# A change to a kernel

A Trainium2 kernel in raw Bass. Each change is traced through the code before it is run; then its result is given, and at the end why.

## The inputs

From the reference program:

~~~python
kernel_name = 'mk_decoder_preln_d2_seqx_r8_0bf1c4'
~~~

The reference program's inputs, by name, type and shape:

~~~text
x: float32 [2, 512, 128]
ctx_1024: float32 [2, 77, 128]
L0_attn_Wq: float32 [128, 128]
L0_attn_Wk: float32 [128, 128]
L0_attn_Wv: float32 [128, 256]
L0_attn_Wg: float32 [128, 256]
L0_attn_gk_w1: float32 [128, 16]
L0_attn_gk_w2: float32 [16, 128]
L0_attn_gk_b: float32 [128]
L0_attn_Wo: float32 [256, 128]
L0_attn_rms_w: float32 [64]
L0_xattn_in_proj_weight: float32 [384, 128]
L0_xattn_in_proj_bias: float32 [384]
L0_xattn_out_w: float32 [128, 128]
L0_xattn_out_b: float32 [128]
L0_ffn_ln1_weight: float32 [128]
L0_ffn_ln1_bias: float32 [128]
L0_ffn_ln2_weight: float32 [128]
L0_ffn_ln2_bias: float32 [128]
L0_ffn_qkv_weight: float32 [192, 128]
L0_ffn_proj_weight: float32 [128, 128]
L0_ffn_router_weight: float32 [8, 128]
L0_ffn_moe_w1: float32 [8, 128, 256]
L0_ffn_moe_w2: float32 [8, 256, 128]
L1_attn_wq: float32 [128, 1024]
L1_attn_wk: float32 [128, 1024]
L1_attn_wv: float32 [128, 1024]
L1_attn_wo: float32 [1024, 128]
L1_attn_rel_bias: float32 [32, 16]
L1_xattn_w_sim: float32 [384]
L1_xattn_b_sim: float32 [1]
L1_xattn_W_qv: float32 [512, 128]
L1_xattn_b_qv: float32 [128]
L1_ffn_W_in: float32 [128, 512]
L1_ffn_b_in: float32 [512]
L1_ffn_W_out: float32 [512, 128]
L1_ffn_b_out: float32 [128]
~~~

## The kernel

This version passes the check below. Parts that the changes do not touch are left out, as marked.

~~~python
from contextlib import ExitStack
import numpy as np
# ... lines 3 to 8 stand in the diff
P = 128
NT = 8
NG = 2
TG = 4
TOK = NT * P
S = TG * P
# ... lines 15 to 19 left out
NC = TOK // CH
CB = S // CH
XH, XD, XS = 16, 8, 77
XN = XH * XS
XBANKS = ((0, 6), (6, 11), (11, 16))
NE, FF = 8, 256
# ... lines 26 to 37 stand in the diff
def offsets(parts):
    at, out = 0, {}
    for name, width in parts:
        out[name] = at
        at += width
    return out, at
ROW, NROW = offsets([("rms", GV), ("bv", P), ("out_b", P), ("b_qv", P), ("b_out", P), ("b_sim", 1)])
WA, NWA = offsets([("q", P), ("k", P), ("gk1", LR), ("vg", 2 * DV), ("o", 2 * P)])
WB, NWB = offsets([("in", 3 * P), ("out", P), ("ctxT", NG * XS), ("qkv", 192), ("proj", P), ("router", NE), ("qv", 4 * P)])
WC, NWC = offsets([("inT", F1), ("out", F1)])
CS, NCS = offsets([("ident", P), ("bd", DV), ("causal", CH), ("head16", XH), ("before", NE * NE)])
def build(nc, x, cols, rows, wa, gk2, wb, wc, ctx_rows, cst, onehot, rel_bias, w1, w2, twq, twk, twv, two, out, stages=6):
# ... lines 50 to 57 stand in the diff
        colp = sb("colp", [P, len(COLS)])
        rowp = sb("rowp", [P, NROW])
        wA = sb("wA", [P, NWA])
# ... lines 61 to 68 left out
        ones = sb("ones", [P, P])
# ... lines 70 to 74 left out
        X = sb("X", [P, NT, P])
# ... lines 76 to 78 left out
        YT = sb("YT", [P, TOK])
# ... lines 80 to 85 left out
        VX = sb("VX", [XS, NG, XH, XD + 1])
        w1s = [sb(f"w1s{u}", [P, FF]) for u in range(2)]
        w2s = [sb(f"w2s{u}", [P, 2, P]) for u in range(2)]
# ... lines 89 to 98 stand in the diff
            H1 = gla("H1", [LR, TOK])
            U = gla("U", [P, TOK])
            LA = gla("LA", [P, TOK])
            reset = gla("reset", [P, TOK])
            G = gla("G", [P, TOK])
            GC = gla("GC", [P, TOK])
            dG = gla("dG", [P, NC])
            E0 = gla("E0", [P, TOK])
# ... lines 107 to 127 left out
        with ExitStack() as held:
            def moe(name, shape):
                return held.enter_context(nc.sbuf_tensor(name, shape, F32))
# ... lines 131 to 143 left out
            ATT = moe("ATT", [P, TOK])
# ... lines 145 to 147 left out
            gs = moe("gs", [P, NT])
            cmpg = moe("cmpg", [P, NT, NE, NE])
            cmpe = moe("cmpe", [P, NT, NE, NE])
# ... lines 151 to 166 stand in the diff
        M = sb("M", [P, NT])
        AS = sb("AS", [P, TG, XS])
        asum = sb("asum", [P, TG])
        arec = sb("arec", [P, TG])
        AST = sb("AST", [XS, S])
        HQ = sb("HQ", [P, TOK])
        HP = sb("HP", [P, TOK])
# ... lines 174 to 190 left out
        ZT = sb("ZT", [P, TOK])
        HT = sb("HT", [P, FB, TOK])
        names = """ld_x ld_a ld_b ld_c ld_bias_in st_bias dve_c act_c pool_c konst_ready
            ln_var ln_rstd ln_y ln_tp ln_yt x_done
            qk_mm h1_mm h1_ready gl_mm u_ready l_ready g_ready e_ready kp_ready qs_ready kp_tp kpt_ready vg_mm vg_ready
            a_mm am_ready kv_mm st_ready o_mm ob_ready sq_ready ss_ready sr_ready og_ready ot_mm ot_ready go_mm
# ... lines 197 to 203 stand in the diff
        block = stack.enter_context(nc.Block())
        @block.sync
        def _(sp):
            xr = x.rearrange("(t p) d -> p t d", p=P)
            for g in range(NG):
                sp.dma_start(X[:, TG * g:TG * g + TG, :], xr[:, TG * g:TG * g + TG, :]).then_inc(sm["ld_x"], 16)
            sp.dma_start(cs[:, :], cst).then_inc(sm["ld_a"], 16)
            sp.dma_start(wA[:, :], wa).then_inc(sm["ld_a"], 16)
            sp.dma_start(wG2[:, :], gk2).then_inc(sm["ld_a"], 16)
            sp.dma_start(colp[:, :], cols).then_inc(sm["ld_a"], 16)
            sp.dma_start(rowp[:, :], bass.AP(tensor=rows.tensor, offset=rows.offset, ap=[[0, P], [1, NROW]])).then_inc(sm["ld_a"], 16)
            sp.dma_start(oh[:, :], onehot).then_inc(sm["ld_bias_in"], 16)
            sp.dma_start(relb[:, :], rel_bias).then_inc(sm["ld_bias_in"], 16)
            sp.dma_start(wB[:, :], wb).then_inc(sm["ld_b"], 16)
            sp.dma_start(ctxr[:, :, :], ctx_rows.rearrange("b s d -> s b d")).then_inc(sm["ld_b"], 16)
            sp.dma_start(wC[:, :], wc).then_inc(sm["ld_c"], 16)
            sp.wait_ge(sm["bias_ready"], 1)
            sp.dma_start(bias_dram, biasr[:, :].rearrange("h (o c) -> h o c", o=1).to_broadcast([TH, P, NREL])).then_inc(sm["st_bias"], 16)
            sp.wait_ge(sm["st_bias"], 16)
            sp.wait_ge(sm["x_done"], 2)
            sp.dma_start(band[:, :, :], bass.AP(tensor=bias_dram.tensor, offset=P - 1, ap=[[NREL - 1, P], [P * NREL, TH], [1, BAND]])).then_inc(sm["ld_band"], 16)
            if stages > 2:
                def expert(e, u):
                    sp.dma_start(w1s[u][:, :], w1[bass.ds(e, 1), :, :].rearrange("e p f -> p (e f)")).then_inc(sm[f"ew{u}"], 16)
                    sp.dma_start(w2s[u][:, :, :], w2[bass.ds(e, 1), :, :].rearrange("e (c p) d -> p (e c) d", p=P)).then_inc(sm[f"ew{u}"], 16)
                for u in range(2):
                    expert(u, u)
                with sp.Fori(1, NE // 2) as i:
                    for u in range(2):
                        sp.wait_ge(sm["hid_mm"], (i * 2 + u) * 4 - 4)
                        sp.wait_ge(sm["eo_mm"], (i * 2 + u) * 2 - 2)
                        expert(i * 2 + u, u)
            if stages > 3:
                def pair_qkv(pair, u):
# ... lines 238 to 255 stand in the diff
                sp.dma_start(outr[:, TG * g:TG * g + TG, :], X[:, TG * g:TG * g + TG, :]).then_inc(sm["ld_out"], 16)
            sp.wait_ge(sm["ld_b"], 32)
            sp.wait_ge(sm["ld_c"], 16)
            sp.wait_ge(sm["ld_band"], 16)
            sp.wait_ge(sm["ld_out"], 16 * NG)
        @block.gpsimd
        def _(pool):
# ... lines 263 to 267 left out
            gp = nc.gpsimd
            gp.memset(konst[:, 0:1], EPS).then_inc(sm["konst_ready"], 1)
            gp.memset(konst[:, 1:2], 1.0).then_inc(sm["konst_ready"], 1)
            gp.memset(reset[:, :], 1.0).then_inc(sm["konst_ready"], 1)
            pool.wait_ge(sm["konst_ready"], 3)
# ... lines 273 to 280 stand in the diff
                pool.wait_ge(sm["qs_ready"], g + 1)
                for h in range(GH):
                    r = slice(GK * h, GK * h + GK)
                    link(gp.tensor_copy(QX[r, TG * g:TG * g + TG, h, :], QS[r, S * g:S * g + S].rearrange("p (t c) -> p t c", c=P)))
            pool.wait_ge(sm["ld_a"], 80)
            for g in range(NG):
# ... lines 287 to 289 left out
                gp.tensor_tensor(v, v, rms, ALU.mult).then_inc(sm["sg_ready"], 1)
            for g in range(NG):
                pool.wait_ge(sm["ob_ready"], TG * g + TG)
                t = slice(TG * g, TG * g + TG)
                gp.tensor_tensor(SQ[:, t, :], OB[:, t, :], OB[:, t, :], ALU.mult).then_inc(sm["sq_ready"], 1)
            if stages > 1:
                pool.wait_ge(sm["kb_ready"], 1)
                for b in range(NG):
                    k = KB[:, b * XS:b * XS + XS].rearrange("p (o s) -> p o s", o=1).to_broadcast([P, XH, XS])
                    m = cs[:, CS["head16"]:CS["head16"] + XH].rearrange("p (h o) -> p h o", o=1).to_broadcast([P, XH, XS])
                    gp.tensor_tensor(KX[:, b, :, :], k, m, ALU.mult).then_inc(sm["kx_ready"], 1)
                for g in range(NG):
                    t = slice(TG * g, TG * g + TG)
                    pool.wait_ge(sm["x_done"], 2 + g - 1)
                    b = row("out_b").rearrange("p (o d) -> p o d", o=1).to_broadcast([P, TG, P])
                    gp.tensor_tensor(XB[:, t, :], X[:, t, :], b, ALU.add).then_inc(sm["xb_ready"], 1)
            if stages > 2:
                for t in range(TG):
# ... lines 308 to 310 left out
                    gp.tensor_copy(a, v).then_inc(sm["at_pool"], 1)
                for g in range(NG):
                    t = slice(TG * g, TG * g + TG)
                    pool.wait_ge(sm["h2_ready"], g + 1)
                    gp.tensor_tensor(X[:, t, :], X[:, t, :], H2[:, t, :], ALU.add).then_inc(sm["xh_ready"], 1)
            if stages > 3:
                def strips(pair, u):
                    for h in range(2):
                        src = band[:, bass.ds(pair * 2 + h, 1), :].rearrange("p o c -> p (o c)")
                        side = (STRIP - BAND) // 2
                        gp.tensor_copy(strip[u][:, h, side:side + BAND], src)
                        gp.tensor_copy(strip[u][:, h, 0:side], src[:, 0:1].to_broadcast([P, side]))
                        ins = gp.tensor_copy(strip[u][:, h, side + BAND:STRIP], src[:, BAND - 1:BAND].to_broadcast([P, side]))
                    ins.then_inc(sm[f"strip{u}"], 1)
                pool.wait_ge(sm["ld_band"], 16)
                for u in range(2):
# ... lines 327 to 333 stand in the diff
                    t = slice(TG * g, TG * g + TG)
                    pool.wait_ge(sm["x_done"], 8 + g - 1)
                    b = row("b_qv").rearrange("p (o d) -> p o d", o=1).to_broadcast([P, TG, P])
                    gp.tensor_tensor(XB[:, t, :], X[:, t, :], b, ALU.add).then_inc(sm["xb_ready"], 1)
            if stages > 5:
                for g in range(NG):
                    t = slice(TG * g, TG * g + TG)
                    pool.wait_ge(sm["x_done"], 10 + g - 1)
                    b = row("b_out").rearrange("p (o d) -> p o d", o=1).to_broadcast([P, TG, P])
                    gp.tensor_tensor(XB[:, t, :], X[:, t, :], b, ALU.add).then_inc(sm["xb_ready"], 1)
        @block.scalar
        def _(act):
# ... lines 346 to 352 left out
            def rstd_of(n, g):
# ... lines 354 to 356 left out
                sc.activation(rstd[:, t], lnv[:, t], ACT.Exp, scale=-0.5).then_inc(sm["ln_rstd"], 1)
# ... lines 358 to 366 left out
            act.wait_ge(sm["konst_ready"], KONST)
            act.wait_ge(sm["ld_a"], 80)
            act.wait_ge(sm["bias_mm"], 1)
            sc.copy(biasr[:, :], bank[0][0:TH, :]).then_inc(sm["bias_ready"], 1)
# ... lines 371 to 430 left out
            for i in range(NT):
                act.wait_ge(sm["px_sub"], i + 1)
                sc.activation(PX[:, i % 2, :, :], PX[:, i % 2, :, :], ACT.Exp, scale=XD ** -0.5).then_inc(sm["px_ready"], 1)
                for j in (0, 2):
                    act.wait_ge(sm["pt_mm"], 4 * i + j + 1)
                    sc.copy(PT[:, i % 2, 4 * j:4 * j + 4, :], bank[3][0:XS, :].rearrange("p (h c) -> p h c", c=P)).then_inc(sm["pt_act"], 1)
# ... lines 437 to 447 left out
            for i in range(NT):
                act.wait_ge(sm["qkv_mm"], i + 1)
                a = P if i < TG else 0
                sc.copy(QKV[:, i, a:192], bank[i % 4][:, a:192]).then_inc(sm["qkv_ready"], 1)
            act.wait_ge(sm["sc_ready"], 1)
            sc.activation(SC[:, :, :, :], SC[:, :, :, :], ACT.Exp, scale=XD ** -0.5).then_inc(sm["se_ready"], 1)
            for g in range(NG):
                act.wait_ge(sm["att_mm"], g + 1)
                sc.copy(ATT[:, S * g:S * g + S], bank[4 + g][:, :]).then_inc(sm["att_ready"], 1)
# ... lines 457 to 461 left out
            sc.activation(lg[:, :, :], lg[:, :, :], ACT.Exp).then_inc(sm["le_ready"], 1)
            with act.Fori(0, NE // 2) as i:
                for u in range(2):
                    act.wait_ge(sm["eo_mm"], i * 4)
                    for j in range(4):
                        fb, half = j // 2, j % 2
                        act.wait_ge(sm["hid_mm"], (i * 2 + u) * 4 + j + 1)
                        sc.activation(HID[u][:, fb, S * half:S * half + S], bank[(0, 1, 3, 4)[j]][:, :],
# ... lines 470 to 472 left out
            act.preload_act_table_set("natural_log_exp_and_others")
            for g in range(NG):
# ... lines 475 to 511 stand in the diff
            sc.activation(rowj[:, :], bank[0][0:1, 0:NG * XS], ACT.Identity, bias=row("b_sim", 1, 1)).then_inc(sm["rj_ready"], 1)
            for g in range(NG):
# ... lines 514 to 516 left out
            for g in range(NG):
                act.wait_ge(sm["as_sub"], g + 1)
                sc.activation(AS[:, :, :], AS[:, :, :], ACT.Exp).then_inc(sm["as_exp"], 1)
# ... lines 520 to 522 left out
                sc.copy(AST[:, :], bank[2][0:XS, :]).then_inc(sm["ast_ready"], 1)
                act.wait_ge(sm["nm_ready"], g + 1)
                sc.activation(eb[:, TG * g:TG * g + TG], M[:, TG * g:TG * g + TG], ACT.Exp, bias=nmb[:, g:g + 1]).then_inc(sm["eb_ready"], 1)
# ... lines 526 to 530 left out
            for g in range(NG):
                for j in range(FB):
                    n = 4 * g + j
                    act.wait_ge(sm["hm_mm"], n + 1)
                    sc.activation(HT[:, j, S * g:S * g + S], bank[n % 4][:, :], ACT.Gelu, bias=col(f"bin{j}"),
                                  scale=sgel[:, j:j + 1]).then_inc(sm["ht_ready"], 1)
        @block.tensor
        def _(pe):
            mm = nc.tensor.matmul
            def tr(out_, in_, n=P):
                return nc.tensor.transpose(out_, in_, ident[0:n, 0:n])
# ... lines 542 to 552 left out
            pe.wait_ge(sm["konst_ready"], KONST)
            mm(bank[0][0:TH, :], relb[:, :], oh[:, :], start=True, stop=True).then_inc(sm["bias_mm"], 1)
# ... lines 555 to 699 left out
            for i in range(NT):
# ... lines 701 to 705 left out
                mm(bank[i % 4][:, a:192], YT[:, P * i:P * i + P], wB_("qkv", 192 - a, a), start=True, stop=True).then_inc(sm["qkv_mm"], 1)
# ... lines 707 to 727 left out
            with pe.Fori(0, NE // 2) as i:
                for u in range(2):
                    pe.wait_ge(sm[f"ew{u}"], i * 32 + 32)
                    for j in range(4):
                        fb, half = j // 2, j % 2
# ... lines 733 to 735 left out
                for u in range(2):
                    for half in range(2):
                        pe.wait_ge(sm["gel_ready"], (i * 2 + u) * 4 + 4)
                        pe.wait_ge(sm["acc_ready"], i * 4 + (half + 1 if u else 0))
                        for t in range(TG):
                            for fb in range(2):
                                ins = mm(bank[5 + half][:, P * t:P * t + P], HID[u][:, fb, S * half + P * t:S * half + P * t + P],
                                         w2s[u][:, fb, :], start=(fb == 0), stop=(fb == 1))
                        ins.then_inc(sm["eo_mm"], 1)
# ... lines 745 to 832 stand in the diff
            norm_t(6, 5, Y)
            pe.wait_ge(sm["rj_ready"], 1)
# ... lines 835 to 842 left out
            for g in range(NG):
# ... lines 844 to 849 left out
                mm(bank[3][:, 0:1], ones[0:1, :], mrow[:, g:g + 1], start=True, stop=True).then_inc(sm["mb_mm"], 1)
# ... lines 851 to 909 left out
        def _(dve):
# ... lines 911 to 931 left out
            def residual(g, src, b, stage, mult=None):
                t = slice(TG * g, TG * g + TG)
                o = bank[b][:, :].rearrange("p (t c) -> p t c", c=P)
                if mult is None:
                    ins = vv.tensor_tensor(X[:, t, :], o, src[:, t, :], ALU.add)
                else:
                    ins = vv.scalar_tensor_tensor(X[:, t, :], o, mult, src[:, t, :], ALU.mult, ALU.add)
                ins.then_inc(sm["x_done"], 1)
# ... lines 940 to 1083 left out
            vv.tensor_tensor(AT[:, TG:NT, :], AT[:, TG:NT, :], A1[:, :, :], ALU.add).then_inc(sm["at_ready"], 1)
            for g in range(NG):
                t = slice(TG * g, TG * g + TG)
                dve.wait_ge(sm["pr_mm"], g + 1)
                vv.tensor_tensor(H2[:, t, :], bank[g][:, :].rearrange("p (t c) -> p t c", c=P), Y[:, t, :], ALU.add).then_inc(sm["h2_ready"], 1)
# ... lines 1089 to 1093 left out
            vv.tensor_tensor(lg[:, :, :], r3, b1(gm[:, :]), ALU.subtract).then_inc(sm["lg_ready"], 1)
# ... lines 1095 to 1109 left out
            with dve.Fori(0, NE // 2) as i:
                for u in range(2):
                    for half in range(2):
                        dve.wait_ge(sm["eo_mm"], (i * 2 + u) * 2 + half + 1)
                        dve.wait_ge(sm["acc_ready"], i * 4 + (half + 1 if u else 0))
                        for t in range(TG):
                            n = TG * half + t
                            ins = vv.scalar_tensor_tensor(X[:, n, :], bank[5 + half][:, P * t:P * t + P],
                                                          gate[:, i * 2 + u, n:n + 1], X[:, n, :], ALU.mult, ALU.add)
                        ins.then_inc(sm["acc_ready"], 1)
            dve.wait_ge(sm["acc_ready"], 2 * NE)
            dve.sem_inc(sm["x_done"], 2)
# ... lines 1122 to 1172 stand in the diff
            for g in range(NG):
                ins = vv.tensor_scalar(RH[:, g, :], wB[:, WB["ctxT"] + XS * g:WB["ctxT"] + XS * g + XS], col("ws3"), col("ws1"), ALU.mult, ALU.add)
            ins.then_inc(sm["rh_ready"], 1)
            norm(6, X, Y, lambda g: dve.wait_ge(sm["x_done"], 6 + g + 1))
            for g in range(NG):
                dve.wait_ge(sm["bs_mm"], g + 1)
                s3 = bank[g][:, 0:TG * XS].rearrange("p (t s) -> p t s", s=XS)
                vv.tensor_reduce(M[:, TG * g:TG * g + TG], s3, AX.X, ALU.max).then_inc(sm["m_ready"], 1)
# ... lines 1181 to 1183 left out
                vv.tensor_tensor(AS[:, :, :], s3, M[:, TG * g:TG * g + TG].rearrange("p (t o) -> p t o", o=1).to_broadcast([P, TG, XS]),
                                 ALU.subtract).then_inc(sm["as_sub"], 1)
                dve.wait_ge(sm["mt_mm"], g + 1)
                vv.tensor_reduce(mrow[:, g:g + 1], bank[4 + g][0:1, :], AX.X, ALU.max).then_inc(sm["mrow_ready"], 1)
# ... lines 1188 to 1197 left out
                vv.tensor_tensor(HP[:, c], HQ[:, c], YT[:, c], ALU.mult).then_inc(sm["hq_ready"], 1)
# ... lines 1199 to 1204 left out
                vv.scalar_tensor_tensor(W0[:, g, :], wB[:, qv + 3 * P:qv + 4 * P], hb[:, g:g + 1], wB[:, qv:qv + P], ALU.mult, ALU.add).then_inc(sm["w0_ready"], 1)
# ... lines 1206 to 1227 left out
            norm(7, X, Y, lambda g: dve.wait_ge(sm["x_done"], 8 + g + 1))
# ... lines 1229 to 1237 left out
            vv.tensor_reduce(amx[:, 0:1], Y[:, :, :].rearrange("p t d -> p (t d)"), AX.X, ALU.max, apply_absolute_value=True).then_inc(sm["ax_ready"], 1)
            steps(0, 4)
            vv.tensor_scalar(sgel[:, :], inw[:, 0:FB], inx[:, 0:1], None, ALU.mult).then_inc(sm["sc_x_ready"], 1)
            for g in range(NG):
                t = slice(TG * g, TG * g + TG)
                link(vv.tensor_scalar(Z[:, t, :], Y[:, t, :], scx[:, 0:1], MAGIC, ALU.mult, ALU.add))
                vv.tensor_scalar(Z[:, t, :], Z[:, t, :], MAGIC, 32767.0, ALU.subtract, ALU.min).then_inc(sm["zq_ready"], 1)
            for g in range(NG):
                dve.wait_ge(sm["zt_mm"], g + 1)
                vv.tensor_scalar(ZT[:, S * g:S * g + S], bank[6 + g][:, :], -32768.0, None, ALU.max).then_inc(sm["zt_ready"], 1)
# ... lines 1248 to 1252 left out
            vv.tensor_reduce(amx[:, 1:2], amxs[:, 0:NG * FB], AX.X, ALU.max).then_inc(sm["ax_ready"], 1)
            steps(1, 4)
            for g in range(NG):
                h = HT[:, :, S * g:S * g + S]
                link(vv.tensor_scalar(h, h, scx[:, 1:2], MAGIC, ALU.mult, ALU.add))
                link(vv.tensor_scalar(h, h, MAGIC, 32767.0, ALU.subtract, ALU.min))
                vv.tensor_scalar(h, h, -32768.0, None, ALU.max).then_inc(sm["hq2_ready"], 1)
            for g in range(NG):
# ... lines 1261 to 1300 stand in the diff
    return (rel > 0) * 16 + np.where(d < 8, d, large)
def constants():
    p = np.arange(P)[:, None]
    before = np.arange(NE)[None, :] < np.arange(NE)[:, None]
# ... lines 1305 to 1355 left out
~~~

## The check

Each version is built for the chip and then run in the instruction-level simulator with its race detector on. The run must end, and the outputs must be finite and agree with the reference within bounds. A version can fail by a data race, a semaphore race, a deadlock, NaN or inf, wrong values, a read of memory that it has not written, or a refusal by the build. The simulator fills memory that was never written with NaN and refuses most reads of bytes that still belong to an earlier tile.

## Change 1, to the kernel above

~~~diff
--- before.py
+++ after.py
@@ -3,6 +3,7 @@
 import concourse.bass as bass
 from concourse import mybir
 F32 = mybir.dt.float32
+F16 = mybir.dt.float16
 ALU = mybir.AluOpType
 ACT = mybir.ActivationFunctionType
 AX = mybir.AxisListType
@@ -26,12 +27,18 @@
 KVH = 4
 TH, TD = 16, 64
 PAIRS = TH // 2
+ROWS = 2 * NT
+BODY = 2 * ROWS
+LAG = 3
+PROJECTIONS = [(kind, b) for kind in "qkv" for b in range(NG)]
+JOBS = len(PROJECTIONS)
+STACK = 12 * 16
 STRIP = 2 * S - P
 NREL = 4 * P
 BAND = 3 * P
 F1 = 512
 FB = F1 // P
-KONST = 9
+KONST = 8
 MAGIC = 1.5 * 2.0 ** 23
 COLS = ["gk_b", "bq", "bk", "ln1w", "ln1b", "ln2w", "ln2b", "ws1", "ws2", "ws3", "bin0", "bin1", "bin2", "bin3"]
 COL = {n: i for i, n in enumerate(COLS)}
@@ -50,8 +57,8 @@
     bias_dram = nc.dram_tensor("bias_rows", [TH, P, NREL], F32, kind="Internal").ap()
     stack = ExitStack()
     with stack:
-        def sb(name, shape):
-            return stack.enter_context(nc.sbuf_tensor(name, shape, F32))
+        def sb(name, shape, dtype=F32):
+            return stack.enter_context(nc.sbuf_tensor(name, shape, dtype))
         def sem(name):
             return stack.enter_context(nc.semaphore(name))
         bank = [stack.enter_context(nc.psum_tensor(f"bank{i}", [P, 512], F32)) for i in range(8)]
@@ -89,10 +96,9 @@
         wqs = [sb(f"wqs{u}", [P, P]) for u in range(2)]
         wks = [sb(f"wks{u}", [P, P]) for u in range(2)]
         wvs = [sb(f"wvs{u}", [P, P]) for u in range(2)]
-        wos = [sb(f"wos{u}", [P, P]) for u in range(2)]
+        wos = [sb(f"wos{u}", [P, 2, P]) for u in range(2)]
         strip = [sb(f"strip{u}", [P, 2, STRIP]) for u in range(2)]
         biasr = sb("biasr", [TH, NREL])
-        zero = sb("zero", [P, 512])
         with ExitStack() as held:
             def gla(name, shape):
                 return held.enter_context(nc.sbuf_tensor(name, shape, F32))
@@ -151,16 +157,18 @@
             rank = moe("rank", [P, NT, NE])
             gate = moe("gate", [P, NE, NT])
             HID = [moe(f"HID{u}", [P, 2, TOK]) for u in range(2)]
-        TQ = [sb(f"TQ{u}", [P, TOK]) for u in range(2)]
-        TK = [sb(f"TK{u}", [P, TOK]) for u in range(2)]
-        TV = [sb(f"TV{u}", [P, NT, P]) for u in range(2)]
+        RAWQ = [sb(f"RAWQ{n}", [P, TOK], F16) for n in ("hi", "lo")]
+        RAWK = [sb(f"RAWK{n}", [P, TOK], F16) for n in ("hi", "lo")]
+        TQ = [sb(f"TQ{u}", [P, 2, TOK], F16) for u in range(2)]
+        TK = [[sb(f"TK{n}{u}", [P, 2, TOK], F16) for n in ("hi", "lo")] for u in range(2)]
+        TV = [sb(f"TV{u}", [P, NT, 2, 2, TD], F16) for u in range(2)]
         SN = sb("SN", [P, 2, 512])
         nmx = sb("nmx", [P, 2])
         PE_ = sb("PEX", [P, 2, 512])
         psm = sb("psm", [P, 4])
         rps = sb("rps", [P, 4])
-        PTT = sb("PTT", [P, 2, 4, P])
-        CXT = sb("CXT", [P, 2, P])
+        PT1 = sb("PT1", [P, 2, 512], F16)
+        PT2 = sb("PT2", [P, 2, 512], F16)
         CTT = sb("CTT", [P, 2, P])
         RH = sb("RH", [P, NG, XS])
         rowj = sb("rowj", [1, NG * XS])
@@ -197,7 +205,8 @@
             kv_x_mm kb_ready kx_ready vx_ready qt_mm qt_ready xb_ready s_mm px_sub px_ready pt_mm pt_act pt_dve xo_mm cx_ready ct_mm ct_ready co_mm
             qkv_mm qkv_ready sc_ready se_ready at_pool at_ready att_mm att_ready pr_mm h2_ready rt_mm lg_ready le_ready gate_ready xh_ready
             ew0 ew1 hid_mm gel_ready eo_mm acc_ready moe_done
-            bias_mm bias_ready tw0 tw1 ts_mm ttr_ready exp_ready tt_mm ptt_ready tpv_mm ctx_ready tx_mm tx_ready rps_ready ld_band strip0 strip1 pair0 pair1 ts0 ts1 sg_ready
+            bias_mm bias_ready tw0 tw1 ts0 ts1 ld_band strip0 strip1 sg_ready
+            pj_mm pj_hi pj_ready stack0 stack1 ts_mm ttr_ready exp_ready rps_ready tt_mm pt1_ready pt2_ready tpv_mm ctt_ready to_mm to_ready
             rh_ready rj_mm rj_ready bs_mm m_ready as_sub as_exp as_ready ast_mm ast_ready hq_mm hq_ready mt_mm mrow_ready mb_mm nm_ready eb_ready hb_mm hb_ready w0_ready f_mm
             wq_ready wqt_mm win_ready ax_ready ax_mm am_one ab_mm sc_x_ready zq_ready zt_mm zt_ready hm_mm ht_ready hx_ready hq2_ready fo_mm ld_out""".split()
         sm = {n: sem(n) for n in names}
@@ -238,18 +247,34 @@
                     for dst, src in ((wqs, twq), (wks, twk), (wvs, twv)):
                         sp.dma_start(dst[u][:, :], src[:, bass.ds(pair * P, P)]).then_inc(sm[f"tw{u}"], 16)
                 def pair_out(pair, u):
-                    sp.dma_start(wos[u][:, :], two[bass.ds(pair * P, P), :]).then_inc(sm[f"ts{u}"], 16)
+                    for h in range(2):
+                        src = two[bass.ds(pair * P + TD * h, TD), :]
+                        for half in (slice(0, TD), slice(TD, P)):
+                            sp.dma_start(wos[u][half, h, :], src).then_inc(sm[f"ts{u}"], 16)
+                def stack_pair(done, u):
+                    sp.wait_ge(sm["pj_ready"], done + 2)
+                    for h in range(2):
+                        rows = slice(TD * h, TD * h + TD)
+                        sp.dma_start(TQ[u][0:TD, h, :], RAWQ[0][rows, :]).then_inc(sm[f"stack{u}"], 16)
+                        sp.dma_start(TQ[u][TD:P, h, :], RAWQ[1][rows, :]).then_inc(sm[f"stack{u}"], 16)
+                    sp.wait_ge(sm["pj_ready"], done + 4)
+                    for h in range(2):
+                        rows = slice(TD * h, TD * h + TD)
+                        for n in range(2):
+                            for half in (slice(0, TD), slice(TD, P)):
+                                sp.dma_start(TK[u][n][half, h, :], RAWK[n][rows, :]).then_inc(sm[f"stack{u}"], 16)
                 for u in range(2):
                     pair_qkv(u, u)
                     pair_out(u, u)
+                stack_pair(0, 0)
+                stack_pair(JOBS, 1)
                 with sp.Fori(1, PAIRS // 2) as i:
-                    sp.wait_ge(sm["tx_mm"], i * 28 - 28 + 6)
-                    pair_qkv(i * 2, 0)
-                    sp.wait_ge(sm["tx_mm"], i * 28 - 28 + 6 + Tasks(False).ready_by_16)
-                    pair_qkv(i * 2 + 1, 1)
                     for u in range(2):
-                        sp.wait_ge(sm[f"pair{u}"], i)
+                        sp.wait_ge(sm["pj_mm"], (i * 2 + u - 1) * JOBS)
+                        pair_qkv(i * 2 + u, u)
+                        sp.wait_ge(sm["to_mm"], (i * 2 + u - 1) * ROWS + 1)
                         pair_out(i * 2 + u, u)
+                        stack_pair((i * 2 + u) * JOBS, u)
             outr = out.rearrange("(t p) d -> p t d", p=P)
             for g in range(NG):
                 sp.wait_ge(sm["x_done"], 2 * (stages - 1) + g + 1)
@@ -273,8 +298,7 @@
             gp.memset(reset[:, :].rearrange("p (c s) -> p c s", s=CH)[:, :, 0:1], 0.0).then_inc(sm["konst_ready"], 1)
             for tile, value in ((QX, 0.0), (AM, 0.0)):
                 gp.memset(tile[:, :, :, :], value).then_inc(sm["konst_ready"], 1)
-            for tile, value in ((ones, 1.0), (zero, 0.0)):
-                gp.memset(tile[:, :], value).then_inc(sm["konst_ready"], 1)
+            gp.memset(ones[:, :], 1.0).then_inc(sm["konst_ready"], 1)
             gp.memset(VX[:, :, :, :], 1.0).then_inc(sm["konst_ready"], 1)
             for g in range(NG):
                 pool.wait_ge(sm["konst_ready"], KONST)
@@ -327,7 +351,7 @@
                     strips(u, u)
                 with pool.Fori(1, PAIRS // 2) as i:
                     for u in range(2):
-                        pool.wait_ge(sm[f"pair{u}"], i)
+                        pool.wait_ge(sm["ttr_ready"], (i * 2 + u - 1) * ROWS)
                         strips(i * 2 + u, u)
             if stages > 4:
                 for g in range(NG):
@@ -475,37 +499,39 @@
                 rstd_of(5, g)
             for g in range(NG):
                 take_yt(4, g)
-            t5 = T5Order()
-            def t5_task(i, body, k):
-                kind, idx, u = body[k]
-                act.wait_ge(sm["tx_mm"], i + k + 1)
-                ins = {
-                    "q": lambda: sc.copy(TQ[u][:, S * idx:S * idx + S], bank[7][:, :]),
-                    "k": lambda: sc.copy(TK[u][:, S * idx:S * idx + S], bank[7][:, :]),
-                    "v": lambda: sc.copy(TV[u][:, TG * idx:TG * idx + TG, :], bank[7][:, :].rearrange("p (t c) -> p t c", c=P)),
-                    "c": lambda: sc.copy(CTT[:, idx % 2, :], bank[7][:, 0:P]),
-                }[kind]()
-                ins.then_inc(sm["tx_ready"], 1)
-            for k in range(6):
-                t5_task(0, t5.first, k)
-            def t5_body(i, last):
-                tasks = t5.tasks(last)
-                for r in range(t5.ROWS):
-                    n = i * 32 + r
+            def high_part(i, j, u):
+                kind, b = PROJECTIONS[j]
+                act.wait_ge(sm["pj_mm"], i + j + 1)
+                src, c = bank[6 + j % 2][:, :], slice(S * b, S * b + S)
+                if kind == "v":
+                    ins = sc.copy(TV[u][:, TG * b:TG * b + TG, :, 0, :], src.rearrange("p (t h d) -> p t h d", h=2, d=TD))
+                else:
+                    ins = sc.copy((RAWQ if kind == "q" else RAWK)[0][:, c], src)
+                ins.then_inc(sm["pj_hi"], 1)
+            for j in range(JOBS):
+                high_part(0, j, 0)
+            def t5_step(i, n, s, last):
+                if s >= 1 and (s <= BODY or not last):
+                    act.wait_ge(sm["tt_mm"], n)
+                    if s >= 3:
+                        act.wait_ge(sm["tpv_mm"], n - 2)
+                    sc.copy(PT1[:, (s - 1) % 2, :], bank[2 + (s - 1) % 2][:, :]).then_inc(sm["pt1_ready"], 1)
+                if s >= 2 and (s <= BODY + 1 or not last):
+                    act.wait_ge(sm["tpv_mm"], n - 1)
+                    if s >= 3:
+                        act.wait_ge(sm["to_mm"], n - 2)
+                    sc.copy(CTT[:, s % 2, :], bank[4][:, P * (s % 2):P * (s % 2) + P]).then_inc(sm["ctt_ready"], 1)
+                if s < BODY or not last:
                     act.wait_ge(sm["ttr_ready"], n + 1)
-                    act.wait_ge(sm["tt_mm"], n + 1)
-                    sc.activation(PE_[:, r % 2, :], SN[:, r % 2, :], ACT.Exp, bias=nmx[:, r % 2:r % 2 + 1], scale=-1.0,
-                                  accum_out=psm[:, r % 4:r % 4 + 1]).then_inc(sm["exp_ready"], 1)
-                    for k in tasks.at(r):
-                        t5_task(i * 28 + 6, tasks.order, k)
-                    act.wait_ge(sm["tt_mm"], n + 1 + 2)
-                    act.wait_ge(sm["tpv_mm"], n + 1)
-                    sc.copy(PTT[:, r % 2, :, :], bank[2 + r % 2][:, :].rearrange("p (t c) -> p t c", c=P)).then_inc(sm["ptt_ready"], 1)
-                for k in tasks.at(t5.ROWS):
-                    t5_task(i * 28 + 6, tasks.order, k)
-            with act.Fori(0, PAIRS // 2 - 1) as i:
-                t5_body(i, False)
-            t5_body(PAIRS // 2 - 1, True)
+                    sc.activation(PE_[:, s % 2, :], SN[:, s % 2, :], ACT.Exp, bias=nmx[:, s % 2:s % 2 + 1], scale=-1.0,
+                                  accum_out=psm[:, s % 4:s % 4 + 1]).then_inc(sm["exp_ready"], 1)
+                job = t5_job(s, last)
+                if job:
+                    j, u, following = job
+                    if j == 0:
+                        act.wait_ge(sm[f"stack{1 - u}"], (i + 1) * STACK)
+                    high_part((i * 2 + 1 + following) * JOBS, j, u)
+            t5_steps(act, t5_step)
             if stages == 4:
                 return
             act.wait_ge(sm["rj_mm"], 1)
@@ -745,88 +771,67 @@
             if stages == 3:
                 return
             norm_t(5, 4, Y)
-            t5 = T5Order()
-            acc = [bank[5], bank[6]]
             pe.wait_ge(sm["ln_yt"], 10)
-            for b in range(2):
-                mm(acc[b][:, :], zero[:, 0:P], zero[:, :], start=True, stop=True, skip_group_check=True)
-            def t5_task(i, body, k, pair_i):
-                kind, idx, u = body[k]
-                pe.wait_ge(sm["tx_ready"], i + k)
-                if kind == "q" and idx == 0:
-                    pe.wait_ge(sm[f"tw{u}"], pair_i * 48 + 48)
-                if kind == "q":
-                    ins = mm(bank[7][:, :], wqs[u][:, :], YT[:, S * idx:S * idx + S], start=True, stop=True)
-                elif kind == "k":
-                    ins = mm(bank[7][:, :], wks[u][:, :], YT[:, S * idx:S * idx + S], start=True, stop=True)
-                elif kind == "v":
+            def project(base, j, u):
+                kind, b = PROJECTIONS[j]
+                o = bank[6 + j % 2]
+                if kind == "v":
                     for t in range(TG):
-                        ins = mm(bank[7][:, P * t:P * t + P], YT[:, S * idx + P * t:S * idx + P * t + P], wvs[u][:, :], start=True, stop=True)
+                        ins = mm(o[:, P * t:P * t + P], YT[:, S * b + P * t:S * b + P * t + P], wvs[u][:, :], start=True, stop=True)
                 else:
-                    ins = tr(bank[7][:, 0:P], CXT[:, idx % 2, :])
-                ins.then_inc(sm["tx_mm"], 1)
-            for k in range(6):
-                t5_task(0, t5.first, k, 0)
-            def t5_body(i, last):
-                tasks = t5.tasks(last)
-                def scores(r):
-                    u, b, qt, h = t5.where(r)
-                    n = i * 32 + r
-                    if r % 16 == 0:
-                        if r == 0:
-                            pe.wait_ge(sm["tx_ready"], i * 28 + 6)
-                        else:
-                            pe.wait_ge(sm["tx_ready"], i * 28 + 6 + tasks.ready_by_16)
-                    pe.wait_ge(sm["ttr_ready"], n - 1 if r >= 2 else n - r)
-                    mm(bank[r % 2][:, :], TQ[u][TD * h:TD * h + TD, S * b + P * qt:S * b + P * qt + P],
-                       TK[u][TD * h:TD * h + TD, S * b:S * b + S], start=True, stop=True).then_inc(sm["ts_mm"], 1)
-                def pv(r):
-                    u, b, qt, h = t5.where(r)
-                    n = i * 32 + r
-                    pe.wait_ge(sm["ptt_ready"], n + 1)
-                    pe.wait_ge(sm["ctx_ready"], n)
+                    ins = mm(o[:, :], (wqs if kind == "q" else wks)[u][:, :], YT[:, S * b:S * b + S], start=True, stop=True)
+                ins.then_inc(sm["pj_mm"], 1)
+            pe.wait_ge(sm["tw0"], 48)
+            for j in range(JOBS):
+                if j >= 2:
+                    pe.wait_ge(sm["pj_ready"], j - 1)
+                project(0, j, 0)
+            pe.sem_inc(sm["to_mm"], 1)
+            def t5_step(i, n, s, last):
+                if s < BODY or not last:
+                    u, b, qt, h = where(s)
+                    if s % ROWS == 0:
+                        pe.wait_ge(sm[f"stack{u}"], (i + s // BODY + 1) * STACK)
+                    if s >= 2:
+                        pe.wait_ge(sm["ttr_ready"], n - 1)
+                    for part in range(2):
+                        ins = mm(bank[s % 2][:, :], TQ[u][:, h, S * b + P * qt:S * b + P * qt + P],
+                                 TK[u][part][:, h, S * b:S * b + S], start=(part == 0), stop=(part == 1))
+                    ins.then_inc(sm["ts_mm"], 1)
+                if s >= 1 and (s <= BODY or not last):
+                    r = s - 1
+                    pe.wait_ge(sm["exp_ready"], n)
+                    if s >= 3:
+                        pe.wait_ge(sm["pt2_ready"], n - 2)
                     for kt in range(TG):
-                        ins = mm(bank[4][:, 0:TD], PTT[:, r % 2, kt, :], TV[u][:, TG * b + kt, TD * h:TD * h + TD],
-                                 start=(kt == 0), stop=(kt == TG - 1))
+                        ins = tr(bank[2 + r % 2][:, P * kt:P * kt + P], PE_[:, r % 2, P * kt:P * kt + P])
+                    ins.then_inc(sm["tt_mm"], 1)
+                if s >= 3:
+                    r = s - 3
+                    u, b, qt, h = where(r)
+                    pe.wait_ge(sm["ctt_ready"], n - 2)
+                    pe.wait_ge(sm["to_ready"], n - 2)
+                    if r % ROWS == 0:
+                        pe.wait_ge(sm[f"ts{u}"], (i + 1) * 64)
+                    mm(bank[5][:, P * (r % 2):P * (r % 2) + P], CTT[:, (s - 1) % 2, :], wos[u][:, h, :], start=True, stop=True).then_inc(sm["to_mm"], 1)
+                if s >= 2 and (s <= BODY + 1 or not last):
+                    r = s - 2
+                    u, b, qt, h = where(r)
+                    for part, (pt, ready) in enumerate(((PT1, "pt1_ready"), (PT2, "pt2_ready"))):
+                        pe.wait_ge(sm[ready], n - 1)
+                        for kt in range(TG):
+                            ins = mm(bank[4][:, P * (s % 2):P * (s % 2) + P], TV[u][:, TG * b + kt, h, :, :].rearrange("p n d -> p (n d)"),
+                                     pt[:, r % 2, P * kt:P * kt + P], start=(part == 0 and kt == 0), stop=(part == 1 and kt == TG - 1))
                     ins.then_inc(sm["tpv_mm"], 1)
-                def out_proj(k):
-                    u, b, qt, h = t5.where(2 * k)
-                    pe.wait_ge(sm["tx_ready"], i * 28 + 6 + tasks.of_ctx(k) + 1)
-                    if k % 8 == 0:
-                        pe.wait_ge(sm[f"ts{u}"], i * 16 + 16)
-                    ins = mm(acc[b][:, P * qt:P * qt + P], CTT[:, k % 2, :], wos[u][:, :], start=False, stop=True, skip_group_check=True)
-                    if k % 8 == 7:
-                        ins.then_inc(sm[f"pair{u}"], 1)
-                scores(0)
-                for r in range(t5.ROWS + 1):
-                    if r + 1 < t5.ROWS:
-                        scores(r + 1)
-                    for k in tasks.at(r):
-                        kind, idx, u = tasks.order[k]
-                        if kind == "c":
-                            pe.wait_ge(sm["ctx_ready"], i * 32 + 2 * idx + 2)
-                        t5_task(i * 28 + 6, tasks.order, k, i + 1 if u == 0 else i)
-                    if r < t5.ROWS:
-                        n = i * 32 + r
-                        pe.wait_ge(sm["exp_ready"], n + 1)
-                        pe.wait_ge(sm["ptt_ready"], n - 1 if r >= 2 else n - r)
-                        for kt in range(TG):
-                            ins = tr(bank[2 + r % 2][:, P * kt:P * kt + P], PE_[:, r % 2, P * kt:P * kt + P])
-                        ins.then_inc(sm["tt_mm"], 1)
-                        if r >= 1:
-                            pv(r - 1)
-                            for k in tasks.out_at(r):
-                                out_proj(k)
-                    if r == t5.ROWS - 1:
-                        pv(r)
-                for k in tasks.out_at(t5.ROWS):
-                    out_proj(k)
-            pe.wait_ge(sm["tx_ready"], 0)
-            pe.sem_inc(sm["tt_mm"], 2)
-            pe.sem_inc(sm["tpv_mm"], 2)
-            with pe.Fori(0, PAIRS // 2 - 1) as i:
-                t5_body(i, False)
-            t5_body(PAIRS // 2 - 1, True)
+                job = t5_job(s, last)
+                if job:
+                    j, u, following = job
+                    if j == 0:
+                        pe.wait_ge(sm[f"tw{u}"], (i + following + 1) * 48)
+                    base = (i * 2 + 1 + following) * JOBS
+                    pe.wait_ge(sm["pj_ready"], base + j - 1)
+                    project(base, j, u)
+            t5_steps(pe, t5_step)
             if stages == 4:
                 return
             mm(bank[0][0:1, 0:NG * XS], col("ws2"), wB_("ctxT", NG * XS), start=True, stop=True).then_inc(sm["rj_mm"], 1)
@@ -1122,51 +1127,57 @@
             if stages == 3:
                 return
             norm(5, X, Y, lambda g: dve.wait_ge(sm["x_done"], 4 + g + 1))
-            t5 = T5Order()
-            def t5_body(i, last):
-                tasks = t5.tasks(last)
-                def add_max(r):
-                    u, b, qt, h = t5.where(r)
-                    n = i * 32 + r
+            def low_part(i, j, u):
+                kind, b = PROJECTIONS[j]
+                dve.wait_ge(sm["pj_hi"], i + j + 1)
+                src, c = bank[6 + j % 2][:, :], slice(S * b, S * b + S)
+                if kind == "v":
+                    hi, lo = (TV[u][:, TG * b:TG * b + TG, :, n, :] for n in range(2))
+                    src = src.rearrange("p (t h d) -> p t h d", h=2, d=TD)
+                else:
+                    hi, lo = (tile[:, c] for tile in (RAWQ if kind == "q" else RAWK))
+                vv.tensor_tensor(lo, src, hi, ALU.subtract).then_inc(sm["pj_ready"], 1)
+            for j in range(JOBS):
+                low_part(0, j, 0)
+            dve.sem_inc(sm["to_ready"], 2)
+            def t5_step(i, n, s, last):
+                if s < BODY or not last:
+                    u, b, qt, h = where(s)
+                    if s % ROWS == 0:
+                        dve.wait_ge(sm[f"strip{u}"], i + s // BODY + 1)
                     dve.wait_ge(sm["ts_mm"], n + 1)
-                    if r % 16 == 0:
-                        dve.wait_ge(sm[f"strip{u}"], i + 1)
-                    dve.wait_ge(sm["exp_ready"], n - 1 if r >= 2 else n - r)
-                    if r >= 2:
-                        inverse(r - 2)
-                    else:
-                        vv.memset(rps[:, 2 + r:3 + r], 0.0)
+                    if s >= 2:
+                        dve.wait_ge(sm["exp_ready"], n - 1)
+                        vv.reciprocal(rps[:, (s - 2) % 4:(s - 2) % 4 + 1], psm[:, (s - 2) % 4:(s - 2) % 4 + 1]).then_inc(sm["rps_ready"], 1)
                     c = P * (TG - 1 - qt)
-                    vv.tensor_tensor_reduce(out=SN[:, r % 2, :], in0=bank[r % 2][:, :], in1=strip[u][:, h, c:c + S], scale=-1.0,
+                    vv.tensor_tensor_reduce(out=SN[:, s % 2, :], in0=bank[s % 2][:, :], in1=strip[u][:, h, c:c + S], scale=-1.0,
                                             scalar=3.0e38, op0=ALU.add, op1=ALU.min,
-                                            accum_out=nmx[:, r % 2:r % 2 + 1]).then_inc(sm["ttr_ready"], 1)
-                def inverse(r):
-                    vv.reciprocal(rps[:, r % 2:r % 2 + 1], psm[:, r % 4:r % 4 + 1]).then_inc(sm["rps_ready"], 1)
-                def context(r):
-                    u, b, qt, h = t5.where(r)
-                    n = i * 32 + r
-                    k = r // 2
-                    dve.wait_ge(sm["tpv_mm"], n + 1 + 2)
-                    dve.wait_ge(sm["rps_ready"], n + 1)
-                    if h == 0:
-                        dve.wait_ge(sm["tx_mm"], i * 28 + 6 + (tasks.of_ctx(k - 2) + 1 if k >= 2 else 0))
-                    vv.tensor_scalar(CXT[:, k % 2, TD * h:TD * h + TD], bank[4][:, 0:TD], rps[:, r % 2:r % 2 + 1], None,
-                                     ALU.mult).then_inc(sm["ctx_ready"], 1)
-                for r in range(t5.ROWS):
-                    add_max(r)
-                    if r >= 2:
-                        context(r - 2)
-                for r in (t5.ROWS - 2, t5.ROWS - 1):
-                    dve.wait_ge(sm["exp_ready"], i * 32 + r + 1)
-                    inverse(r)
-                    context(r)
-            with dve.Fori(0, PAIRS // 2 - 1) as i:
-                t5_body(i, False)
-            t5_body(PAIRS // 2 - 1, True)
-            for u in range(2):
-                dve.wait_ge(sm[f"pair{u}"], PAIRS // 2)
-            for g in range(NG):
-                residual(g, X, 5 + g, 3)
+                                            accum_out=nmx[:, s % 2:s % 2 + 1]).then_inc(sm["ttr_ready"], 1)
+                elif s <= BODY + 1:
+                    dve.wait_ge(sm["exp_ready"], n - 1)
+                    vv.reciprocal(rps[:, (s - 2) % 4:(s - 2) % 4 + 1], psm[:, (s - 2) % 4:(s - 2) % 4 + 1]).then_inc(sm["rps_ready"], 1)
+                if s >= 3:
+                    r = s - 3
+                    u, b, qt, h = where(r)
+                    dve.wait_ge(sm["to_mm"], n - 1)
+                    dve.wait_ge(sm["rps_ready"], n - 2)
+                    dve.wait_ge(sm["to_ready"], n - 1)
+                    x_tile = X[:, TG * b + qt, :]
+                    vv.scalar_tensor_tensor(x_tile, bank[5][:, P * (r % 2):P * (r % 2) + P], rps[:, r % 4:r % 4 + 1], x_tile,
+                                            ALU.mult, ALU.add).then_inc(sm["to_ready"], 1)
+                if s >= 1 and (s <= BODY or not last):
+                    r = s - 1
+                    dve.wait_ge(sm["pt1_ready"], n)
+                    if s >= 3:
+                        dve.wait_ge(sm["tpv_mm"], n - 2)
+                    vv.tensor_tensor(PT2[:, r % 2, :], bank[2 + r % 2][:, :], PT1[:, r % 2, :], ALU.subtract).then_inc(sm["pt2_ready"], 1)
+                job = t5_job(s, last)
+                if job:
+                    j, u, following = job
+                    low_part((i * 2 + 1 + following) * JOBS, j, u)
+            t5_steps(dve, t5_step)
+            dve.wait_ge(sm["to_ready"], TH * NT + 2)
+            dve.sem_inc(sm["x_done"], 2)
             if stages == 4:
                 return
             dve.wait_ge(sm["ld_b"], 32)
@@ -1261,40 +1272,24 @@
                 dve.wait_ge(sm["fo_mm"], g + 1)
                 dve.wait_ge(sm["xb_ready"], 4 + g + 1)
                 residual(g, XB, 6 + g, 5, inx[:, 1:2])
-class T5Order:
-    ROWS = 32
-    first = [("q", 0, 0), ("k", 0, 0), ("v", 0, 0), ("q", 1, 0), ("k", 1, 0), ("v", 1, 0)]
-    @staticmethod
-    def where(r):
-        return r // 16, r // 8 % 2, r // 2 % 4, r % 2
-    def tasks(self, last):
-        return Tasks(last)
-class Tasks:
-    def __init__(self, last):
-        self.rows = {}
-        self.order = []
-        proj = {2 * n + 1: (kind, b, 1) for n, (kind, b, _) in enumerate(T5Order.first)}
-        if not last:
-            proj |= {17 + 2 * n: (kind, b, 0) for n, (kind, b, _) in enumerate(T5Order.first)}
-        for r in range(T5Order.ROWS + 1):
-            jobs = []
-            if r in proj:
-                jobs.append(proj[r])
-            if (r % 2 == 0 and r >= 4):
-                jobs.append(("c", (r - 4) // 2, 0))
-            if r == T5Order.ROWS:
-                jobs.append(("c", 15, 0))
-            self.rows[r] = list(range(len(self.order), len(self.order) + len(jobs)))
-            self.order += jobs
-        self.ready_by_16 = 1 + max(k for k, (kind, _, u) in enumerate(self.order) if u == 1)
-    def at(self, r):
-        return self.rows[r]
-    def of_ctx(self, k):
-        return self.order.index(("c", k, 0))
-    def out_at(self, r):
-        if r == T5Order.ROWS:
-            return [14, 15]
-        return [(r - 5) // 2] if r % 2 and r >= 5 else []
+def where(r):
+    r = r % BODY
+    return r // ROWS, r // (2 * TG) % NG, r // 2 % TG, r % 2
+def t5_steps(engine, step):
+    for s in range(LAG):
+        step(0, s, s, False)
+    with engine.Fori(0, PAIRS // 2 - 1) as i:
+        for s in range(LAG, LAG + BODY):
+            step(i, i * BODY + s, s, False)
+    i = PAIRS // 2 - 1
+    for s in range(LAG, LAG + BODY):
+        step(i, i * BODY + s, s, True)
+def t5_job(s, last):
+    for u, first, following in ((1, LAG, 0), (0, LAG + ROWS, 1)):
+        j, odd = divmod(s - first, 2)
+        if 0 <= j < JOBS and not odd and not (last and following):
+            return j, u, following
+    return None
 def rel_bucket(rel):
     d = np.abs(rel)
     large = 8 + sum((d * d >= 64 * 2 ** k).astype(np.int64) for k in range(1, 8))
~~~

### Trace

1. Hunks in order.
- Constants: `F16`, `ROWS`=16, `BODY`=32, `LAG`=3, `JOBS`=6, `STACK`=192; `KONST` goes 9 to 8.
- `sb` takes a dtype; `wos` becomes [P,2,P]; `zero` goes.
- New F16 tiles are `RAWQ`, `RAWK`, `TQ`, `TK`, `TV`, `PT1`, `PT2`; `PTT` and `CXT` go.
- The semaphore names change.
- SP: `pair_out` issues four DMAs, `stack_pair` twelve, and the loop waits change.
- Pool: the `zero` memset goes, and strips wait on `ttr_ready`.
- ACT, PE and DVE: the T5 section becomes `t5_step`, with banks 0/1 scores, 2/3 transposes, 4 context, 5 output and 6/7 projections. DVE adds straight into `X`.
- `T5Order` and `Tasks` become `where`, `t5_steps`, `t5_job`.

2. Does `KONST` match? Increments: EPS, 1.0, reset, the reset column, QX, AM, ones, VX. That is 8, so it matches.

3. Arithmetic. `TQ` holds Q hi on partitions 0-63 and lo on 64-127. `TK[u][0]` holds K hi in both halves and `TK[u][1]` K lo. Two matmuls give (hi+lo)(hi+lo). In `TV`, axis 3 is hi/lo, so bank 4 has V-hi context on 0-63 and V-lo on 64-127. `wos` repeats its 64 rows in both halves, so contraction over 128 sums them. `rps` scales the row before it joins `X`. The algebra is right. Exponentials are at most 1, so fp16 does not overflow there.

4. Operands. Scores and context matmuls are fp16 by fp16 into fp32 PSUM; `CTT` by `wos` is fp32. `vv.tensor_tensor(lo, src, hi, ...)` has one PSUM input. Writes of fp16 go to SBUF only. The DMAs keep their dtype. Nothing here is illegal.

5. Loop coverage. The prologue runs s=0,1,2; `Fori(0, 3)` runs s=3..34 for i=0,1,2; the last body uses i=3. Scores rows: 3 + 3·32 + 29 (s=3..31) = 128. Output rows: 4·32 = 128. The final wait `TH * NT + 2` = 130 equals 2 + 128. Parity slots s%2 and s%4 survive since 32 divides by 4.

6. DMA counts. `stack_pair` issues 4 + 8 = 12 DMAs, 192. `pair_out` issues 4, 64, matching `(i + 1) * 64`. QKV weights add 48 per pair. PE's first `stack0` wait is 192; at i=0, s=32 it is 384. Its second batch starts after `pj_ready` >= 14, which follows a PE projection at s=21, after PE's wait at s=0. No wait is met by the wrong batch.

7. Can SP deadlock with PE? SP at i=1,u=0 waits `pj_mm`>=6, loads pair 2, waits `to_mm`>=17 (row 15, at s=18), then `pj_ready`>=14 and 16, met at s=21 and s=25. PE at s=19 needs `tw0`>=96, loaded before the `to_mm` wait. PE at s=32 needs the stack, issued by then. For u=1, `to_mm`>=33 comes at s=34, pair 3 weights are already issued for s=3 of i=1, and `stack1` is needed at s=16. The last trip has the same shape. There is no cycle.

8. Reuse of RAW tiles. Job 0 on ACT waits `stack{1 - u}` >= (i+1)·192, so every DMA reading the RAW tiles has ended; DVE's lo write follows `pj_hi`. `TQ[0]` is rewritten after the s=21 projection, while its last scores are at s=15. `TV[0]` is rewritten from s=27, and its last read is at s=17. `TV` is ready at s=2, because `pt2_ready` comes from DVE after all six `low_part` calls.

9. Score chain at step n. Bank s%2 waits `ttr_ready`>=n-1, which is row n-2. `SN` waits `exp_ready`>=n-1. `PE_` is guarded by ACT's `tt_mm`>=n. Transposes into bank 2+r%2 wait `pt2_ready`>=n-2, row n-3. `PT1` and `PT2` wait `tpv_mm`>=n-2. ACT and DVE both read a transpose bank, but DVE waits `pt1_ready`>=n. This chain is closed.

10. Banks 6/7: PE waits `pj_ready`>=base+j-1, so job j-2 has left the bank. ACT and DVE read in turn through `pj_hi`.

11. Bank 4 is used in two 128-column halves. Could PE write one while ACT reads the other? The context matmul of row n-2 comes after `pe.wait_ge(sm["ctt_ready"], n - 2)` in the same step, so row n-3's copy is over. The bank is exclusive by that line.

12. Bank 5 has the same two halves. PE writes row n-3 at `bank[5][:, P * (r % 2):...]` after `to_ready`>=n-2. DVE's `sem_inc(to_ready, 2)` makes row r worth r+3, so n-2 means row n-5. At n=4, PE writes row 1 into columns 128-255 with `to_ready`>=2, met by the seed alone. DVE may then still be reading row 0 from columns 0-127 of that bank.

13. Does another PE wait before that write order it? At n=4, `ttr_ready`>=3 is DVE step 2. `exp_ready`>=4 implies `ttr_ready`>=4, DVE step 3, but the reduce precedes the `scalar_tensor_tensor` of row 0 in that step. `pt2_ready`>=2 is DVE step 2. `ctt_ready`>=2 is ACT step 3, which needs no more of DVE. `pt2_ready`>=3, issued after the row 0 read, is waited only in the later context block. So no edge orders DVE's read of row 0 before PE's write of row 1. A middle trip, n=40, is alike: `to_ready`>=38 covers row 35, while row 36 may be in reading.

14. Do the different bytes excuse it? The halves are disjoint, and same-half reuse (rows n-5 and n-3) is ordered. The Trainium skill's PSUM page states that a TensorE write and a VectorE read in one bank and quadrant collide even at disjoint columns, and that guarding goes by bank. All 128 partitions are touched by both. In time the overlap is unlikely, as PE has transposes and the exp to wait for, so a detector working from simulated times or bytes could stay silent.

15. Rest. `pj_ready`, `strip` counts (1 at s=0, i+1 at s=16, i+2 at s=32) and pool waits of 16 rows hold. Bank 0 after T5 is covered by `exp_ready` of row 127. `x_done` gains 2 as before. SBUF grows about 14 KiB; the total cannot be formed.

16. Weighing. Values, counts and liveness hold. The one open place is bank 5, unordered between the PE write of row r+1 and the DVE read of row r. The forecast is a bank conflict, with real doubt over whether the detector judges by bank order or by bytes.

Verdict before the run: it fails with a data race (chance of passing: 48 in 100).

### Result

The version failed with a data race.

~~~text
PsumBankConflict: PSUM bank conflict (core 0): PE WRITE(bank5) and the earlier DVE READ(bank5) both use PSUM bank 5, partitions 0-31, and nothing orders them: the earlier instruction is DVE instruction #417 and engine PE is only synchronized with DVE instructions through #416.
Prior Instruction I-4847 : DVE TensorScalarPtr wait:S[to_ready]>=R[DVE_tmp_4837] out=[dt.float32@X_set:[[1024, 128], [1, 128]]] in=[dt.float32@bank5_set:[[512, 128], [1, 128]], dt.float32@rps_set:[[4, 128], [1, 1]], dt.float32@X_set:[[1024, 128], [1, 128]]] op0=AluOpType.mult reverse0=False op1=AluOpType.add reverse1=False apply_transpose=False is_tensor_scalar_addr=False is_scalar_tensor_tensor=True is_tensor_tensor_scan=False negate_second_output=False  update:S[to_ready]++1
Current Instruction I-2426 :  PE Matmult wait:S[to_ready]>=R[PE_tmp_2367] out=[dt.float32@bank5_set+128:[[512, 128], [1, 128]]] in=[dt.float32@wos0_set+128:[[256, 128], [1, 128]], dt.float32@CTT_set+128:[[256, 128], [1, 128]]] start_tensor_calc=True stop_tensor_calc=True tile_size=(128, 128) tile_position=(0, 0)  update:S[to_mm]++1
~~~

## Trying a fix

Steps 12 and 13 found this fault: the message's DVE read of `bank5` (#417) is row r, the PE write at +128 is row r+1, and PE is synchronized only through #416. Row n-4 is worth n-1 with the seed, so the `to_ready` wait must be n-1.

~~~diff
--- before.py
+++ after.py
@@ -811,5 +811,5 @@
                     u, b, qt, h = where(r)
                     pe.wait_ge(sm["ctt_ready"], n - 2)
-                    pe.wait_ge(sm["to_ready"], n - 2)
+                    pe.wait_ge(sm["to_ready"], n - 1)
                     if r % ROWS == 0:
                         pe.wait_ge(sm[f"ts{u}"], (i + 1) * 64)
~~~

At step n, PE now writes row n-3 only after DVE has read row n-4; at n=3 the seed of 2 suffices. DVE's opposite wait, `to_mm` >= n-1, already covers its row. DVE reaches the read of row n-4 in step n-1, which needs only PE step n-1 and earlier, so no cycle arises. Banks 0 to 4, 6 and 7 are already exclusive. Hidden fp16 accuracy or a later hazard remains the risk, and it is modest. Chance of passing: 88 in 100.

The patched version passed the check.

The run confirms that `to_ready` >= n-1 orders the bank 5 pair and that no deadlock, wrong values or hidden fault follows in the simulator; the patched version was not run on a chip. The patch cures the fault. It gives up the overlap of PE's write of row n-3 with DVE's read of row n-4, so the two column halves of bank 5 no longer work as a double buffer. The printed code shows no other place to mend.

## Why change 1 failed

The rule is in the message and in the Trainium skill's PSUM page: a TensorE write and a VectorE read in one bank and quadrant collide even at disjoint columns. Before the change, bank 5 collected the output of all pairs, and DVE read it once, after waiting for `pair0` and `pair1`. A chip could raise `PSUM_COLLISION` and return wrong data whenever the two overlap in time; not run.

The trace in hindsight. The forecast was right, by the real cause. Step 13's remark that `exp_ready`>=4 reaches the reduce but not the read fits "only synchronized with DVE instructions through #416". The doubt in step 14, whether the detector judges by bytes or simulated times, is settled: it reports "partitions 0-31" and "nothing orders them", though the columns are disjoint. Step 11 closed bank 4 by `ctt_ready`>=n-2; that wait and both halves of the bank are unchanged in the patched version, which passed. The SBUF total in step 15 rested on left-out lines; the version built.

To carry over. When a double buffer is made of two column halves of one PSUM bank and both engines touch the same 32-partition quadrant, check that each TensorE write is ordered after the other engine's read of the previous row, not only after that of the row that last used the same half.
